# Staging buffers of the second batch's block combinations: splitting `eb` per block, the store to `b_d`, and the `d_bs` counts

A Trainium2 kernel in raw Bass, reviewed for correctness before it was run.

## The reference

~~~python
import numpy as np
import jax
import jax.numpy as jnp
def _softmax(x, axis=-1):
    return jax.nn.softmax(x, axis=axis)
def _gelu(x):
    return jax.nn.gelu(x, approximate=True)
def _silu(x):
    return jax.nn.silu(x)
def _sigmoid(x):
    return jax.nn.sigmoid(x)
def _layernorm(x, axis=-1, eps=1e-05):
    m = jnp.mean(x, axis=axis, keepdims=True)
    v = jnp.var(x, axis=axis, keepdims=True)
    return (x - m) / jnp.sqrt(v + eps)
def _scatter_add(tgt, idx, src, axis=0):
    return tgt.at[idx].add(src)
def _segment_sum(src, seg, n):
    return jax.ops.segment_sum(src, seg, n)
kernel_name = 'mk_seq_preln_d1_jaxref_r4_43890f'
def setup_inputs(seed: int=0):
    np.random.seed(seed)
    _w = jnp.asarray
    def _L0_attn_setup():
        import jax, jax.numpy as jnp
        import numpy as np
        HEADS = 32
        key = jax.random.key(seed)
        ks = jax.random.split(key, 5)
        H = 1024
        B, S = (2, 512)
        w_scale = 1.0 / np.sqrt(H)
        return {'x': jax.random.normal(ks[0], (B, S, H), dtype=jnp.float32), 'attn_qkvw': jax.random.normal(ks[1], (H, 3 * H), dtype=jnp.float32) * w_scale, 'attn_qkvb': jax.random.normal(ks[2], (3 * H,), dtype=jnp.float32) * 0.02, 'attn_ow': jax.random.normal(ks[3], (H, H), dtype=jnp.float32) * w_scale, 'attn_ob': jax.random.normal(ks[4], (H,), dtype=jnp.float32) * 0.02}
    _L0_attn_in = _L0_attn_setup()
    def _L0_ffn_setup():
        import jax, jax.numpy as jnp
        import numpy as np
        D = 1024
        F = 2752
        B, S = (4, 512)
        key = jax.random.key(seed)
        k_x, k_g, k_u, k_d = jax.random.split(key, 4)
        scale = 0.02
        return {'x': jax.random.normal(k_x, (B, S, D), dtype=jnp.float32), 'W_gate': jax.random.normal(k_g, (F, D), dtype=jnp.float32) * scale, 'W_up': jax.random.normal(k_u, (F, D), dtype=jnp.float32) * scale, 'W_down': jax.random.normal(k_d, (D, F), dtype=jnp.float32) * scale}
    _L0_ffn_in = _L0_ffn_setup()
    _d = {'L0_attn_x': _L0_attn_in['x'], 'L0_attn_attn_qkvw': _L0_attn_in['attn_qkvw'], 'L0_attn_attn_qkvb': _L0_attn_in['attn_qkvb'], 'L0_attn_attn_ow': _L0_attn_in['attn_ow'], 'L0_attn_attn_ob': _L0_attn_in['attn_ob'], 'L0_ffn_W_gate': _L0_ffn_in['W_gate'], 'L0_ffn_W_up': _L0_ffn_in['W_up'], 'L0_ffn_W_down': _L0_ffn_in['W_down']}
    _x0 = _d['L0_attn_x']
    _d['L0_attn_x'] = jax.random.normal(jax.random.fold_in(jax.random.key(seed), 1), (2, 1024, 1024), dtype=_x0.dtype)
    del _x0
    return _d
def reference(L0_attn_x, L0_attn_attn_qkvw, L0_attn_attn_qkvb, L0_attn_attn_ow, L0_attn_attn_ob, L0_ffn_W_gate, L0_ffn_W_up, L0_ffn_W_down):
    def _L0_attn_ref(x, attn_qkvw, attn_qkvb, attn_ow, attn_ob):
        import jax, jax.numpy as jnp
        import numpy as np
        HEADS = 32
        B, S, H = x.shape
        hd = H // HEADS
        scale = 1.0 / np.sqrt(hd)
        qkv = x @ attn_qkvw + attn_qkvb
        qkv = qkv.reshape(B, S, 3, HEADS, hd)
        q = jnp.transpose(qkv[:, :, 0], (0, 2, 1, 3))
        k = jnp.transpose(qkv[:, :, 1], (0, 2, 1, 3))
        v = jnp.transpose(qkv[:, :, 2], (0, 2, 1, 3))
        scores = jnp.einsum('bhqd,bhkd->bhqk', q, k) * scale
        probs = jax.nn.softmax(scores, axis=-1)
        ctx = jnp.einsum('bhqk,bhkd->bhqd', probs, v)
        ctx = jnp.transpose(ctx, (0, 2, 1, 3)).reshape(B, S, H)
        return ctx @ attn_ow + attn_ob
    def _L0_ffn_ref(x, W_gate, W_up, W_down):
        import jax, jax.numpy as jnp
        import numpy as np
        D = 1024
        F = 2752
        B, S = (4, 512)
        out_shape = x.shape[:-1] + (W_down.shape[0],)
        xt = x.reshape(-1, x.shape[-1])
        up = xt @ W_up.T
        gate = jax.nn.silu(xt @ W_gate.T)
        y = gate * up @ W_down.T
        return y.reshape(out_shape)
    x = L0_attn_x
    x = x + _L0_attn_ref(_layernorm(x, axis=-1), L0_attn_attn_qkvw, L0_attn_attn_qkvb, L0_attn_attn_ow, L0_attn_attn_ob)
    x = x + _L0_ffn_ref(_layernorm(x, axis=-1), L0_ffn_W_gate, L0_ffn_W_up, L0_ffn_W_down)
    return x
_drawn_inputs = setup_inputs
def setup_inputs(seed=0):
    import zlib
    import numpy as np
    out = dict(_drawn_inputs(seed))
    spreads = {}
    factors = {'L0_attn_attn_qkvb': 2.756, 'L0_attn_attn_ob': 2.815}
    for name, (base, spread) in spreads.items():
        noise = np.random.default_rng([zlib.crc32(name.encode()), seed]).standard_normal(out[name].shape)
        drawn = base * np.exp(spread * noise) if base else spread * noise
        out[name] = jnp.asarray(drawn.astype(out[name].dtype))
    for name, factor in factors.items():
        out[name] = (out[name] * factor).astype(out[name].dtype)
    return out
~~~

## The kernel before

This version read memory that it had not written, or went out of bounds:

~~~text
RuntimeError: Attempt to read data for sbuf tensor eb_133 (id: 102) accessed memory that's potentially conflicting with
  - el0_138 (line 571, 
~~~

Parts that the change does not touch are left out, as marked.

~~~python
import concourse.bass as bass
from concourse import mybir
from contextlib import ExitStack
B, S, H, HEADS, HD, F = 2, 1024, 1024, 32, 32, 2752
P = 128
KT = H // P
TT = S // P
NF = (F + P - 1) // P
FL = F - (NF - 1) * P
GH = 8
NG = HEADS // GH
ALL = B * HEADS
VW = 66
NPU = 5
LAG = 3
LEAD = 48
PACE = 3
AHEAD = 11
EPS = 1e-5
SCALE = HD ** -0.5
POOL_PL = (1, 4, 7, 10, 13)
NU = NF - 1
CH = NF // 2
DP = TT // 2 * B
AHEAD_G = 5
RING = 7
NW = 3 * NG
FIRST = [(0,), (1,), (2, 3), (4, 5), (6, 7)]
PARTS = [[(0, 0)], [(1, 1), (0, 1), (0, 0)], [(1, 1), (0, 1)], [(0, 1), (0, 0)], [(1, 1), (0, 1), (0, 0), (1, 0)], [(1, 0)], [(1, 1)]]
TAKEN = [0, 2, 4, 6, 8, 10, 11, 11, 11]
PLACE = [(0, 1, 2, 3, 4, 5, 6), (1, 2, 4)]
WHOLE = (0, 3, 5, 6)
# ... lines 33 to 383 left out
def feed_forward(step):
# ... lines 385 to 398 left out
    for m, at_, hi, lo in ((0, (NU - 1, 1), (NU - 1, 3), (NU - 1, 4)), (1, (NU - 1, 2), (NU - 1, 4), (NU - 1, 5)),
                           (2, (NU - 1, 4), (NU - 1, 6), (NU, 0))):
        then(*at_, ("bload", PLACE[1][m]))
        then(*hi, ("bhi", 1, m))
        then(*lo, ("blo", 1, m))
# ... lines 404 to 410 left out
    then(late - 1, 2, ("hsp", 2))
    for f, at_ in enumerate([(late - 2, 1)] * 4 + [(late - 2, 2)] * 4 + [(late - 2, 4)] * 3):
        then(*at_, ("tload", f))
    for f, at_ in enumerate([(late - 2, q) for q in (3, 3, 4, 4, 5, 5, 6, 6)] + [(late - 1, 0), (late - 1, 0), (late - 1, 1)]):
        then(*at_, ("tsp", f))
    ready = []
    for i, (u, q) in enumerate(order):
        want = needs[min(i + AHEAD_G, len(order) - 1)]
        for v in (want[0] - 1, want[0]):
# ... lines 420 to 514 left out
def of_block_of(b, q):
    return of_block(b, PLACE[b].index(q))
def of_down(q, j, n=0):
    return (0, 0, DP, 2 * DP, 4 * DP, 5 * DP, 6 * DP)[q] + (2 * j + n if q == 3 else j) + 1
# ... lines 519 to 539 left out
SEMS = ["d_const", "d_w", "g_wh", "v_wl", "p_tr", "a_xh", "v_xl", "v_st", "v_var", "a_sd", "v_rq", "v_n", "d_s", "v_ss",
# ... lines 541 to 543 left out
        "d_o0", "d_o1", "a_oh", "v_ol", "d_bo", "d_ct0", "d_ct1", "d_ct2", "d_xr0", "d_xr1", "d_xr2", "g_xr", "p_o", "v_o", "v_os",
        "d_ys0", "d_ys1", "d_ys2", "a_e", "v_e", "d_bs", "a_bh", "v_bl", "d_g0", "d_g1", "g_s", "a_gh", "v_gl",
        "p_g", "a_x", "v_po", "a_sl", "v_h", "g_hs", "v_ms", "g_t", "a_th", "v_tl", "a_sh", "v_sl", "a_dx", "v_dp", "g_y", "d_out", "p_y", "v_one"] + [f"d_x{t}" for t in range(4)] + [f"d_t{i}" for i in range(2 * CH)] + [f"d_a{q}" for q in range(7)]
SEMS += [f"d_b{q}" for q in range(7)] + [f"d_h{i}" for i in range(3)] + [f"d_yi{i}" for i in range(4)] + [f"d_n{t}" for t in range(TT)]
def program(nc, x, wqkv, bqkv, wo, bo, wgu, wt, wd, ident, out):
    f32, f32r = mybir.dt.float32, mybir.dt.float32r
    ALU, ACT, AX = mybir.AluOpType, mybir.ActivationFunctionType, mybir.AxisListType
    ctx = ExitStack()
    with ctx:
        s = {name: ctx.enter_context(nc.semaphore(name)) for name in SEMS}
        ps = [ctx.enter_context(nc.psum_tensor(f"ps{i}", [P, 512], f32)) for i in range(8)]
        def sb(name, shape, dt=f32):
            return ctx.enter_context(nc.sbuf_tensor(name, shape, dt))
# ... lines 557 to 565 left out
        mx = sb("mx", [P, 2, TT, 2])
        mm = sb("mm", [P, 2, TT])
        zt = [sb(f"zt{i}", [P, HD]) for i in range(2)]
        zone = nc.sbuf_base + (base - nc.sbuf_base) % 1024
        def at(name, kb, shape, dt=f32, start=None):
            return nc.alloc_sbuf_tensor_at(name, shape, dt, offset=(zone if start is None else start) + int(1024 * kb))
        wh = at("wh", 0, [P, 2, KT, 256], f32r)
        wl = at("wl", 16, [P, 2, KT, 256], f32r)
        wraw = at("wraw", 32, [P, KT, 256])
        stg = [at(f"stg{i}", 40 + 4 * i, [P, 2, 512], f32r) for i in range(2)]
        qst = [at(f"qst{i}", 48 + 8 * i, [98, S], f32r) for i in range(3)]
        kst = [at(f"kst{i}", 52 + 8 * i, [98, S], f32r) for i in range(3)]
        pu = [at(f"pu{i}", 72 + 4 * i, [P, 512]) for i in range(NPU)]
        pl = [at(f"pl{i}", 72 + 4 * i, [P, 512], f32r) for i in range(NPU)]
        ph = [at(f"ph{i}", 74 + 4 * i, [P, 512], f32r) for i in range(NPU)]
        uu = [at(f"uu{i}", 92 + 4 * i, [65, S]) for i in range(2)]
        mh = at("mh", 100, [TT, 2, P], f32r)
        ml = at("ml", 101, [TT, 2, P], f32r)
        vt = [at(f"vt{i}", (102, 118.5)[i], [P, TT, GH, VW], f32r) for i in range(2)]
        ca, cb, cr = ([at(f"{n}{i}", (135, 72)[i] + k, [P, 512]) for i in range(2)] for n, k in (("ca", 0), ("cb", 2), ("cr", 4)))
        ch, cl = ([at(f"{n}{i}", (135, 72)[i] + k, [P, 512], f32r) for i in range(2)] for n, k in (("ch", 2), ("cl", 4)))
        ln_x = [at(f"ln_x{i}", 80 + 4 * i, [P, H]) for i in range(4)]
        ln_n = [at(f"ln_n{i}", (40, 44, 120, 124)[i], [P, H]) for i in range(4)]
        ln_s = at("ln_s", 135, [P, H])
        turn = {1: [at(f"turn1_{t}", (145, 149, 141, 40, 44)[t % 5], [P, H]) for t in range(TT)],
                2: [at(f"turn2_{t}", 64 + 4 * (t % 2), [P, H]) for t in range(TT)],
                3: [at(f"turn3_{t}", 64 + 4 * (t % 2), [P, H]) for t in range(TT)]}
        ct = [at(f"ct{i}", (0, 8, 24)[i], [P, 2, KT, P], f32r) for i in range(3)]
        xr = [at(f"xr{i}", (145, 149, 44)[i], [P, H]) for i in range(3)]
        oraw = [at(f"oraw{i}", (32, 16)[i], [P, KT, 256]) for i in range(2)]
        bo_b = at("bo_b", 141, [P, H])
        eb = at("eb", 48, [P, 7, 4, P])
        eh = [at(f"eh{i}", kb, [P, 4, P], f32r) for i, kb in enumerate((62, 128, 130, 132))]
        el = [at(f"el{i}", 48 + 2 * q, [P, 4, P], f32r) for i, q in enumerate(WHOLE)]
        bq = [(72, None), (88, None), (104, None)] + [(16 * i, base) for i in range(4)]
        bh = [at(f"bh{q}", kb, [P, 4, 512], f32r, start) for q, (kb, start) in enumerate(bq)]
        bl = [at(f"bl{q}", kb + 8, [P, 4, 512], f32r, start) for q, (kb, start) in enumerate(bq)]
        braw = [at(f"braw{q}", kb + 8, [P, 4, 512], f32, start) for q, (kb, start) in enumerate(bq)]
        whole = [at(f"whole{q}", kb, [P, 4, 512]) for q, kb in enumerate((80, 96, 112, 120, 128, 48, 56))]
        graw = [at(f"graw{i}", 16 + 8 * i, [P, 2, KT, P]) for i in range(2)]
        gh = [at(f"gh{i}", (32, 36, 40, 8, 12, 0, 4)[i], [P, 4, P], f32r) for i in range(RING)]
        gl = [at(f"gl{i}", (34, 38, 42, 10, 14, 2, 6)[i], [P, 4, P], f32r) for i in range(RING)]
        gs = [[at(f"gs{i}_{n}", (136, 141)[i] + 2 * n, [P, 4, P]) for n in range(2)] for i in range(2)]
        gx, gu = (at(f"g{n}", kb, [P, 512]) for n, kb in zip("xu", (44, 46)))
        gy, gz = ([at(f"g{n}{i}", kb - 4 * i, [P, 512]) for i in range(2)] for n, kb in zip("yz", (149, 151)))
        hs = [at(f"hs{i}", 120 + 2 * i, [P, 512]) for i in range(4)]
        tq = [(88 + 4 * i, None) for i in range(8)] + [(16 + 4 * i, base) for i in range(4)] + [(4 * i, base) for i in range(4)] + [(32 + 4 * i, base) for i in range(6)]
        th = [at(f"th{i}", kb, [P, 512], f32r, start) for i, (kb, start) in enumerate(tq)]
        tl = [at(f"tl{i}", kb + 2, [P, 512], f32r, start) for i, (kb, start) in enumerate(tq)]
        traw = [at(f"traw{i}", kb + 2, [P, 512], f32, start) for i, (kb, start) in enumerate(tq)]
        tt = [[at(f"tt{i}_{n}", kb, [P, 512], f32, start) for n, (kb, start) in enumerate(places)]
              for i, places in enumerate([[(56, base), (58, base), (60, base)], [(62, base), (142, None), (144, None)],
                                                                                                [(120, None), (122, None), (124, None)]])]
        sh = [at(f"sh{i}", (48, 59, 128)[i], [P, CH, P], f32r) for i in range(3)]
        sl_ = [at(f"sl{i}", (53.5, 64.5, 82.5)[i], [P, CH, P], f32r) for i in range(3)]
        sraw = [at(f"sraw{i}", (53.5, 64.5, 82.5)[i], [P, CH, P]) for i in range(3)]
        blocks = {n: [at(f"block_{n}{j}", kb + 2 * j + (54 if n == "x" and j > 4 else 0), [P, 512]) for j in range(DP)] for n, kb in zip("xuyz", (72, 0, 16, 32))}
        yb = [at(f"yb{i}", (70, 146, 148, 153)[i], [P, 512]) for i in range(4)]
        def internal(name, shape):
            return nc.dram_tensor(name, shape, f32, kind="Internal").ap()
        q_d = internal("q_d", (2, B * H, S))
        k_d = internal("k_d", (2, B * H, S))
        c_d = internal("c_d", (2, B * H, S))
# ... lines 629 to 631 left out
        y_d = internal("y_d", (B, S, H))
        b_d = internal("b_d", (P, 11, 4, 512))
        a_d = internal("a_d", (B, 7, P, CH, S // 2))
        plan = schedule()
        def halves(half):
            return slice(512 * half, 512 * half + 512)
        def tile_of(t):
            return slice(P * t, P * t + P)
        def tile_at(m):
            return 4 * (m % 2) + m // 2
        def tr_bank(n, t, g):
            return ps[4 * (n - 2) + 2 * (t % 2) + g]
        def last_use(u, q):
            return of_product(u, q if u % NF < NU else q + 1)
        split_order = [(u, q) for u in range(B * NF) for q in range(operands(u))]
        def ring_free(n):
            return last_use(*split_order[n - RING]) if n >= RING else 0
        def bank_read(n):
            b, r = divmod(n, 7 * NU + 3)
            u, q = b * NF + min(r // 7, NU), r - 7 * min(r // 7, NU)
            if q == 0:
                return "a_x", u + 1
            return "v_po", of_sum(u, q - 1 if q < 3 or u % NF == NU else q)
        def gu_operand(u, q):
            raw, (s0, s1) = graw[u % 2], gs[u % 2]
            if u % NF == NU:
                return raw[:, 0, 4 * q:4 * q + 4, :]
            return (raw[:, 0, 0:4, :], s1[:, :, :], raw[:, 1, 0:4, :], s0[:, :, :], raw[:, 1, 4:8, :], raw[:, 0, 4:8, :], s1[:, :, :])[q]
        def block_raw(b, m):
            return (braw if b else whole)[PLACE[b][m]]
        def parts_of(n, i):
            return [eb[:, q, :, :] if n == 3 else whole[q][:, :, tile_of(i)] for q in range(7)]
        def block_free(b, q):
            return of_product(NF * b - 2, q) if q in (1, 2, 4) else of_product(NF * b - 1, {0: 0, 3: 1, 6: 1, 5: 2}[q])
        def slice_free(m):
            u = B * NF - 1
            return of_product(u - 1, (1, 1, 1, 1, 2, 2, 2, 2, 4, 4, 4)[m]) if m < CH else of_product(u, 2)
        def slice_loads(m):
            return sum(len(PARTS[q]) for q in range(m // CH % 2, m // CH + 1, 2))
        def slice_temps(m):
            return tt[(m - CH) % 3]
        def down_read(v):
            q, j = divmod(v, DP)
            return ("v_dp", of_down(q, j, 1)) if q else ("a_dx", j + 1)
        def pe_program(e):
            pe = Line(e, s)
            freed, groups = {}, 0
            a_free, scored = [("v_mx", 0), ("v_mx", 0)], 0
            def product3(dst, ah, al, bh, bl, k, last):
                e.matmul(dst, ah, bh, start=(k == 0), stop=False)
                e.matmul(dst, al, bh, start=False, stop=False)
                return e.matmul(dst, ah, bl, start=False, stop=last)
            for what, *at_ in plan:
                if what == "tr":
                    n, t, g = at_
                    if n == 1:
                        bk = ps[6 + groups % 2]
                        pe.wait_ge(*freed[groups % 2])
                        freed[groups % 2] = ("v_xl", of_tr(n, t, g))
                        groups += 1
                        src = turn[n][t]
                    elif n == 0:
                        bk = ps[2 * (t % 2) + g]
# ... lines 695 to 714 left out
                elif what == "v":
                    g, t, k = at_
                    if k == 0:
# ... lines 718 to 722 left out
                        pe.wait_ge("v_xl", of_tr(g // NG, t if g % NG == 0 else TT - 1, 1))
                    z, w = tile_of(t), 3 * g % 2
                    i = product3(ps[6 + nb][:, 0:256], xh[:, k, z], xl[:, k, z], wh[:, w, k, :], wl[:, w, k, :], k, k == KT - 1)
                    if k == KT - 1:
                        i.then_inc(s["p_v"], 1)
                elif what == "qk":
                    c, kind, half, k = at_
                    u = 3 * (c // 2) + 1 + kind
                    if k == 0:
# ... lines 732 to 736 left out
                        freed[nb] = ("v_ql", of_qk(c, kind, half))
                    cols, z = tile_of(c % 2), halves(half)
                    i = product3(ps[6 + nb][:, :], wh[:, u % 2, k, cols], wl[:, u % 2, k, cols], xh[:, k, z], xl[:, k, z], k, k == KT - 1)
                    if k == KT - 1:
                        i.then_inc(s["p_qk"], 1)
                elif what == "a":
# ... lines 743 to 747 left out
                    a_free[n] = ("v_mx", of_tile(j, t, half))
                    e.matmul(ps[2 + n][:, :], qst[j % 3][0:96, tile_of(t)], kst[j % 3][0:96, halves(half)],
                             start=True, stop=True).then_inc(s["p_a"], 1)
                elif what == "mrow":
# ... lines 752 to 758 left out
                elif what == "p":
# ... lines 760 to 764 left out
                    pe.wait_ge("a_ph", n - 2)
                    e.matmul(ps[(n - 1) % 2][:, :], kst[j % 3][:, tile_of(t)], qst[j % 3][:, halves(half)],
                             start=True, stop=True).then_inc(s["p_st"], 1)
                elif what == "ctx":
# ... lines 769 to 795 left out
                elif what == "g":
# ... lines 797 to 806 left out
                    else:
                        terms = [[(0, 0)], [(0, 3), (1, 6)], [(1, 5)]][q]
                    for i, (w, x_) in enumerate(terms):
                        r = of_operand(u, w)
                        pe.wait_ge("v_gl", r)
                        if b and x_ in WHOLE:
                            pe.wait_ge(f"d_b{x_}", 32)
                        else:
# ... lines 815 to 839 left out
        def act_program(e):
            act = Line(e, s)
            for what, *at_ in plan:
# ... lines 843 to 851 left out
                elif what == "trh":
# ... lines 853 to 859 left out
                    act.wait_ge("p_tr", of_tr(n, t, g))
                    e.activation(xh[:, 4 * g:4 * g + 4, tile_of(t)], bk[:, :].rearrange("p (k c) -> p k c", k=4), ACT.Copy).then_inc(s["a_xh"], 1)
                elif what == "vh":
                    g, t = at_
# ... lines 864 to 883 left out
                    j, t, half = at_
                    n = of_tile(j, t, half)
                    bk, sl = ps[(n - 1) % 2], (n - 1) % NPU
                    act.wait_ge("p_st", n)
                    act.wait_ge("p_pv", n - NPU)
                    e.activation(pu[sl][:, :], bk[:, :], ACT.Exp, scale=SCALE).then_inc(s["a_p"], 1)
                    e.activation(ph[sl][:, :], bk[:, :], ACT.Exp, scale=SCALE).then_inc(s["a_ph"], 1)
                elif what == "u":
                    j, half = at_
                    act.wait_ge("p_pv", of_tile(j, TT - 1, half))
                    act.wait_ge(f"d_u{j % 2}", 48 * (j // 2))
                    e.activation(uu[j % 2][:, halves(half)], ps[4 + half][0:65, :], ACT.Copy).then_inc(s["a_u"], 1)
                elif what == "ch":
                    c, half = at_
                    n = of_part(c, half)
                    i = int(n == 2 * B * KT)
                    act.wait_ge("g_cs", 2 * n)
                    bias = bqkv_c[:, 2 * KT + c % KT:2 * KT + c % KT + 1]
                    e.activation(ch[i][:, :], ca[i][:, :], ACT.Identity, bias=bias).then_inc(s["a_ch"], 1)
                elif what == "ohi":
                    i, n = at_
                    k, z = slice(2 * n, 2 * n + 2), slice(256 * i, 256 * i + 256)
                    act.wait_ge(f"d_o{i % 2}", 16 * (i // 2 + 1))
                    act.wait_ge("p_qk", of_qk(B * KT - 1, 1, i // 2))
                    act.wait_ge("p_v", of_v(B * NG - 1, TT - 1))
                    e.activation(xh[:, k, z], oraw[i % 2][:, k, :], ACT.Copy).then_inc(s["a_oh"], 1)
                elif what == "e":
                    n, i = at_
                    part = parts_of(n, i)
                    if n == 3:
                        act.wait_ge("v_bl", of_block(0, 6))
                        act.wait_ge("d_bs", 80 * i)
                    moves = ((0, 0, 0), (5, 0, 1), (2, 1, 0), (6, 1, 1))
                    for q, m, g in moves:
                        act.wait_ge("p_tr", of_tr(n, 2 * i + m, g))
                        src = tr_bank(n, m, g)[:, :].rearrange("p (k c) -> p k c", k=4)
                        to = eh[WHOLE.index(q)][:, :, :] if n == 3 and q in (5, 6) else part[q]
                        e.activation(to, src, ACT.Copy).then_inc(s["a_e"], 1)
                    if n == 3:
                        for k, q in enumerate((0, 3)):
                            act.wait_ge("v_e", of_pair(n, i) - 7)
                            e.activation(eh[k][:, :, :], part[q], ACT.Copy).then_inc(s["a_e"], 1)
                elif what == "bhi":
                    b, m = at_
                    q = PLACE[b][m]
                    if b:
                        act.wait_ge(f"d_b{q}", 16)
                        act.wait_ge("p_g", block_free(b, q))
                    else:
                        act.wait_ge("v_e", of_pair(2, 3))
                        act.wait_ge("p_o", of_o(B * TT - 1, 1) if q >= 3 else 0)
                    for i in range(2):
                        z = slice(2 * i, 2 * i + 2)
                        e.activation(bh[q][:, z, :], block_raw(b, m)[:, z, :], ACT.Copy).then_inc(s["a_bh"], 1)
                elif what == "gsp":
                    u, q = at_
                    n = of_operand(u, q) - 1
                    act.wait_ge(f"d_g{u % 2}", 16 * (u // 2 + 1))
                    if u % NF < NU and q in (1, 2, 3, 6):
                        act.wait_ge("g_s", of_weights(u, {1: 2, 2: 1, 3: 0, 6: 3}[q]))
                    act.wait_ge("p_g", ring_free(n))
                    if n < RING:
                        act.wait_ge("p_o", of_o(B * TT - (3, 1)[n > 4], 1))
# ... lines 947 to 983 left out
        def dve_program(e):
# ... lines 985 to 1001 left out
            for what, *at_ in plan:
# ... lines 1003 to 1049 left out
                elif what == "trl":
                    n, t, g = at_
                    bk = ps[6 + bank_of["tr", n, t, g]] if n == 1 else ps[2 * (t % 2) + g]
                    dve.wait_ge("a_xh", of_tr(n, t, g))
                    z, k = tile_of(t), slice(4 * g, 4 * g + 4)
                    e.tensor_tensor(xl[:, k, z], bk[:, :].rearrange("p (k c) -> p k c", k=4), xh[:, k, z], ALU.subtract).then_inc(s["v_xl"], 1)
                elif what == "wlo":
# ... lines 1057 to 1099 left out
                    sl = (n - 1) % NPU
                    if not on_pool(n - 1):
                        dve.wait_ge("a_ph", n)
                        e.tensor_tensor(pl[sl][:, :], pu[sl][:, :], ph[sl][:, :], ALU.subtract).then_inc(s["v_pl"], 1)
                elif what == "zinv":
                    c, = at_
                    dve.wait_ge(f"d_z{c % 2}", 16 * (c // 2 + 1))
                    e.reciprocal(zt[c % 2][:, :], zt[c % 2][:, :]).then_inc(s["v_r"], 1)
                elif what == "cl":
                    c, half = at_
                    n = of_part(c, half)
                    i = int(n == 2 * B * KT)
                    dve.wait_ge("a_ch", n)
                    bias = bqkv_c[:, 2 * KT + c % KT:2 * KT + c % KT + 1]
                    e.scalar_tensor_tensor(cl[i][:, :], ca[i][:, :], bias, ch[i][:, :], ALU.add, ALU.subtract).then_inc(s["v_cl"], 1)
                elif what == "olo":
                    i, n = at_
                    k, z = slice(2 * n, 2 * n + 2), slice(256 * i, 256 * i + 256)
                    dve.wait_ge("a_oh", i * 4 + n + 1)
                    e.tensor_tensor(xl[:, k, z], oraw[i % 2][:, k, :], xh[:, k, z], ALU.subtract).then_inc(s["v_ol"], 1)
                elif what == "osum":
                    n, half = at_
                    z = halves(half)
                    dve.wait_ge("p_o", of_o(n, half))
                    dve.wait_ge("g_xr", n + 1)
                    e.tensor_tensor(xr[n % 3][:, z], ps[6 + bank_of["o", n, half]][:, :], xr[n % 3][:, z], ALU.add).then_inc(s["v_o"], 1)
                elif what == "e":
                    n, i = at_
                    first, copied = of_pair(n, i - 1) if i else 16 * (n - 2), of_pair_hi(n, i - 1) if i else 16 * (n - 2)
                    part = parts_of(n, i)
                    b12, b21, b22 = (tr_bank(n, m, g)[:, :].rearrange("p (k c) -> p k c", k=4) for m, g in ((1, 0), (0, 1), (1, 1)))
                    dve.wait_ge("d_bs", 80 * i if n == 3 else 0)
                    dve.wait_ge("p_tr", of_tr(n, 2 * i + 1, 1))
                    dve.wait_ge("a_e", copied + 3)
                    e.tensor_tensor(part[3], b12, part[0], ALU.subtract).then_inc(s["v_e"], 1)
                    dve.wait_ge("a_e", copied + 4)
                    e.tensor_tensor(part[2], b22, part[2], ALU.subtract).then_inc(s["v_e"], 1)
                    dve.wait_ge("v_e", first + 1)
                    e.tensor_tensor(part[1], b22, part[3], ALU.subtract).then_inc(s["v_e"], 1)
                    dve.wait_ge("v_e", first + 3)
                    e.scalar_tensor_tensor(part[4], b21, -1.0, part[1], ALU.mult, ALU.add).then_inc(s["v_e"], 1)
                    if n == 3:
                        e.tensor_tensor(el[2][:, :, :], b21, eh[2][:, :, :], ALU.subtract).then_inc(s["v_e"], 1)
                        e.tensor_tensor(el[3][:, :, :], b22, eh[3][:, :, :], ALU.subtract).then_inc(s["v_e"], 1)
                        for k, q in enumerate((0, 3)):
                            dve.wait_ge("a_e", copied + 5 + k)
                            e.tensor_tensor(el[k][:, :, :], part[q], eh[k][:, :, :], ALU.subtract).then_inc(s["v_e"], 1)
                elif what == "blo":
                    b, m = at_
                    q = PLACE[b][m]
                    for i in range(2):
                        z = slice(2 * i, 2 * i + 2)
                        dve.wait_ge("a_bh", of_block(b, m) - 1 + i)
                        e.tensor_tensor(bl[q][:, z, :], block_raw(b, m)[:, z, :], bh[q][:, z, :], ALU.subtract).then_inc(s["v_bl"], 1)
                elif what == "gsp":
                    u, q = at_
                    n = of_operand(u, q) - 1
                    dve.wait_ge("a_gh", n + 1)
                    e.tensor_tensor(gl[n % RING][:, :, :], gu_operand(u, q), gh[n % RING][:, :, :], ALU.subtract).then_inc(s["v_gl"], 1)
                elif what == "g":
                    u, q = at_
                    if q == 0:
                        continue
# ... lines 1163 to 1165 left out
                    if u % NF == NU:
                        dve.wait_ge("a_x", u + 1)
                        if q == 1:
                            dve.wait_ge("v_h", of_hidden(u - 1, 1))
                            dve.wait_ge("g_hs", 4 * (u // 2))
                            for i, (to, a) in enumerate(((gy[u % 2], 5), (gz[u % 2], 4))):
                                dve.wait_ge(f"d_a{a}", 16 * (u // 2))
                                e.memset(to[0:P - FL, :], 0.0).then_inc(s["v_ms"], 1)
# ... lines 1174 to 1330 left out
        def sp_program(e):
# ... lines 1332 to 1335 left out
            for what, *at_ in plan:
                if what == "xload":
                    t, = at_
                    sp.wait_ge("v_n", of_norm(0, t - 4) if t >= 4 else 0)
                    copy(ln_x[t % 4][:, :], x[0, tile_of(t), :], f"d_x{t % 4}")
                    if t == 1:
                        copy(idt[:, :], ident, "d_const")
                        copy(bqkv_c[:, :], bqkv, "d_const")
                elif what == "sload":
                    t, = at_
                    sp.wait_ge("v_ss", t)
                    copy(ln_s[:, :], x[1, tile_of(t), :], "d_s")
                elif what == "nload":
                    n, t = at_
                    if n == 1:
                        if t in (3, 4):
                            sp.wait_ge(f"d_stg{t - 3}", 32 * (of_qk(KT - 1, 1, 1) // 2))
                        elif t > 4:
                            sp.wait_ge("p_tr", of_tr(1, t - 5, 1))
                        src = x[1, tile_of(t), :]
                    else:
                        if t >= 2:
# ... lines 1358 to 1371 left out
                        else:
                            for i in range(3):
                                sp.wait_ge(f"d_ys{i}", 16 * len(range(i, B * TT, 3)))
                        src = y_d[n - 2, tile_of(tile_at(t)), :]
                    copy(turn[n][t][:, :], src, f"d_n{t}")
                elif what == "wload":
# ... lines 1378 to 1381 left out
                elif what == "qkst":
# ... lines 1383 to 1386 left out
                    for part in range(2):
                        copy((q_d, k_d)[kind][part, tile_of(c), halves(half)], stg[sl][:, part, :], f"d_stg{sl}")
                elif what == "stack":
                    j, = at_
# ... lines 1391 to 1394 left out
                    rows = slice(HD * j, HD * j + HD)
                    for r, (qp, kp) in enumerate(((0, 0), (0, 1), (1, 0))):
                        copy(qst[j % 3][HD * r:HD * r + HD, :], q_d[qp, rows, :], f"d_st{j % 3}")
                        copy(kst[j % 3][HD * r:HD * r + HD, :], k_d[kp, rows, :], f"d_st{j % 3}")
# ... lines 1399 to 1419 left out
                elif what == "cin":
                    c, half = at_
                    n = of_part(c, half)
                    i, z, q = int(n == 2 * B * KT), tile_of(c), halves(half)
                    sp.wait_ge(f"d_r{c % 2}", 16 * (c // 2 + 1))
                    if i:
# ... lines 1426 to 1433 left out
                elif what == "cst":
                    c, half = at_
                    n = of_part(c, half)
                    i, z, q = int(n == 2 * B * KT), tile_of(c), halves(half)
                    sp.wait_ge("v_cl", n)
                    copy(n_d[0, z, q], ch[i][:, :], "d_cs")
# ... lines 1440 to 1452 left out
                elif what == "ctload":
                    n, = at_
                    b, t = divmod(n, TT)
                    if n < 3:
                        sp.wait_ge("p_qk", of_qk(B * KT - 1, int(n > 0), 1))
                        sp.wait_ge("p_v", of_v(B * NG - 1, TT - 1))
                    else:
                        sp.wait_ge("p_o", of_o(n - 3, 1))
                    sp.wait_ge("d_cs", 32 * of_part(KT * b + KT - 1, 1))
                    for part in range(2):
                        src = n_d[part, H * b:H * b + H, tile_of(t)].rearrange("(k p) c -> p k c", p=P)
                        copy(ct[n % 3][:, part, :, :], src, f"d_ct{n % 3}")
                elif what == "xrload":
                    n, = at_
                    b, t = divmod(n, TT)
                    if n >= 3:
                        sp.wait_ge(f"d_ys{n % 3}", 16 * (n // 3))
                        sp.wait_ge("v_os", n - 2)
                    elif n == 2:
                        for i in range(2):
                            sp.wait_ge(f"d_stg{i}", 32 * (of_qk(B * KT - 1, 1, 1) // 2))
                    else:
                        sp.wait_ge("p_tr", of_tr(1, TT - 1, 1))
                    copy(xr[n % 3][:, :], x[b, tile_of(t), :], f"d_xr{n % 3}")
                elif what == "ystore":
                    n, = at_
                    b, t = divmod(n, TT)
                    sp.wait_ge("v_o", of_o(n, 1))
                    copy(y_d[b, tile_of(t), :], xr[n % 3][:, :], f"d_ys{n % 3}")
                elif what == "bst":
                    n, i = at_
                    sp.wait_ge("a_e", of_pair_hi(n, i))
                    sp.wait_ge("v_e", of_pair(n, i))
                    copy(b_d[:, 0:7, :, tile_of(i)], eb[:, :, :, :], "d_bs")
                    for k in range(4):
                        copy(b_d[:, 7 + k, :, tile_of(i)], eh[k][:, :, :], "d_bs")
                elif what == "bload":
                    q, = at_
                    sp.wait_ge("d_bs", 80 * 4)
                    sp.wait_ge("p_g", block_free(1, q))
                    copy(braw[q][:, :, :], b_d[:, q, :, :], f"d_b{q}")
                    if q in WHOLE:
                        copy(bh[q][:, :, :], b_d[:, 7 + WHOLE.index(q), :, :], f"d_b{q}")
                elif what == "gin":
                    u, = at_
                    if u >= 2:
                        sp.wait_ge("v_gl", of_operand(u - 2, operands(u - 2) - 1))
                    elif u:
                        sp.wait_ge("p_o", of_o(B * TT - 2, 1))
                    else:
                        sp.wait_ge("v_ol", 16)
                    if u % NF < NU:
                        copy(graw[u % 2][:, :, :, :], wgu[u % NF // 2 + CH * (u % 2)], f"d_g{u % 2}")
                    else:
                        copy(graw[u % 2][:, 0, :, :], wt, f"d_g{u % 2}")
                elif what == "ast":
                    g, = at_
                    b, f = divmod(g, CH)
                    for half in range(2):
                        sp.wait_ge("v_h", of_hidden(2 * g + 1, half))
                    sp.wait_ge("v_ms", 2 * (b + (f == CH - 1)))
                    for q, src in ((0, gy[0]), (5, gy[1]), (4, gz[1])):
                        copy(a_d[b, q, :, f, :], src[:, :], f"d_a{q}")
                    for q, n in ((3, 0), (2, 1), (1, 2), (6, 3)):
                        sp.wait_ge("g_hs", 4 * g + n + 1)
                        copy(a_d[b, q, :, f, :], hs[n][:, :], f"d_a{q}")
                elif what == "hin":
                    v, = at_
                    q, j = divmod(v, DP)
                    b, i = divmod(j, TT // 2)
                    sp.wait_ge(f"d_a{q}", 16 * CH * (b + 1))
                    if v >= 3:
                        sp.wait_ge("p_y", v - 2)
                    elif v == 2:
                        sp.wait_ge("p_g", of_product(B * NF - 1, 0))
                    else:
                        sp.wait_ge("d_bs", 80 * 4)
                    copy(sraw[v % 3][:, :, :], a_d[b, q, :, :, tile_of(i)], f"d_h{v % 3}")
                elif what == "tload":
                    m, = at_
                    q, f = divmod(m, CH)
                    a = m % (2 * CH)
                    if q >= 2:
                        sp.wait_ge("p_y", DP * (q - 1))
                    else:
                        sp.wait_ge("p_g", slice_free(m))
                    if len(PARTS[q]) > 1:
                        sp.wait_ge("g_t", of_combined(m - 3))
                        for i in (3, 2, 1, 6, 4, 5, 0):
                            sp.wait_ge(f"d_a{i}", 16 * CH * B)
                    for n, (fh, nh) in enumerate(PARTS[q]):
                        to = slice_temps(m)[n - 1] if n else traw[a]
                        copy(to[:, :], wd[tile_of(f + CH * fh), halves(nh)], f"d_t{a}")
                elif what == "yin":
                    block, j = at_
                    n = of_y_part(block, j) - 1
                    (b, i), (t, nh) = divmod(j, TT // 2), {"x": (0, 0), "u": (0, 1), "y": (4, 0), "z": (4, 1)}[block]
                    sp.wait_ge("g_y", n - 3 if n >= 4 else 0)
                    copy(yb[n % 4][:, :], y_d[b, tile_of(i + t), halves(nh)], f"d_yi{n % 4}")
                elif what == "out":
                    block, j = at_
                    (b, i), (t, nh) = divmod(j, TT // 2), {"x": (0, 0), "u": (0, 1), "y": (4, 0), "z": (4, 1)}[block]
                    if block in "zy":
                        sp.wait_ge("g_y", of_y_part(block, j))
                    else:
                        sp.wait_ge("v_dp", of_down({"x": 5, "u": 6}[block], j))
                    copy(out[b, tile_of(i + t), halves(nh)], blocks[block][j][:, :], "d_out")
            sp.wait_ge("d_out", 16 * 4 * DP)
        bank_of = {}
# ... lines 1562 to 1579 left out
def kernel(L0_attn_x, L0_attn_attn_qkvw, L0_attn_attn_qkvb, L0_attn_attn_ow, L0_attn_attn_ob,
# ... lines 1581 to 1601 left out
    args = [nc.dram_tensor(f"in_{n}", a.shape, mybir.dt.from_np(a.dtype), kind="ExternalInput").ap() for n, a in arrays.items()]
    args.append(nc.dram_tensor("out_0", (B, S, H), mybir.dt.float32, kind="ExternalOutput").ap())
# ... lines 1604 to 1607 left out
~~~

## The change

For the second batch, seven combinations of transposed blocks are built in SBUF, stored to `b_d`, and loaded back once the first batch's operands are free. Blocks 0, 3, 5 and 6 are split into high and low parts on the spot, and each low part takes over the place of its raw block. The single `eb` tensor becomes seven tensors, so the store reads blocks 1, 2 and 4 from `eb` and the low parts from `el`, the tensor that wrote them. Eleven stores per step now count 176 on `d_bs`, and the waits follow.

~~~diff
--- before.py
+++ after.py
@@ -593,9 +593,9 @@
         ct = [at(f"ct{i}", (0, 8, 24)[i], [P, 2, KT, P], f32r) for i in range(3)]
         xr = [at(f"xr{i}", (145, 149, 44)[i], [P, H]) for i in range(3)]
         oraw = [at(f"oraw{i}", (32, 16)[i], [P, KT, 256]) for i in range(2)]
         bo_b = at("bo_b", 141, [P, H])
-        eb = at("eb", 48, [P, 7, 4, P])
+        eb = [at(f"eb{q}", 48 + 2 * q, [P, 4, P]) for q in range(7)]
         eh = [at(f"eh{i}", kb, [P, 4, P], f32r) for i, kb in enumerate((62, 128, 130, 132))]
         el = [at(f"el{i}", 48 + 2 * q, [P, 4, P], f32r) for i, q in enumerate(WHOLE)]
         bq = [(72, None), (88, None), (104, None)] + [(16 * i, base) for i in range(4)]
         bh = [at(f"bh{q}", kb, [P, 4, 512], f32r, start) for q, (kb, start) in enumerate(bq)]
@@ -659,9 +659,9 @@
             return (raw[:, 0, 0:4, :], s1[:, :, :], raw[:, 1, 0:4, :], s0[:, :, :], raw[:, 1, 4:8, :], raw[:, 0, 4:8, :], s1[:, :, :])[q]
         def block_raw(b, m):
             return (braw if b else whole)[PLACE[b][m]]
         def parts_of(n, i):
-            return [eb[:, q, :, :] if n == 3 else whole[q][:, :, tile_of(i)] for q in range(7)]
+            return [eb[q][:, :, :] if n == 3 else whole[q][:, :, tile_of(i)] for q in range(7)]
         def block_free(b, q):
             return of_product(NF * b - 2, q) if q in (1, 2, 4) else of_product(NF * b - 1, {0: 0, 3: 1, 6: 1, 5: 2}[q])
         def slice_free(m):
             u = B * NF - 1
@@ -911,9 +911,9 @@
                     n, i = at_
                     part = parts_of(n, i)
                     if n == 3:
                         act.wait_ge("v_bl", of_block(0, 6))
-                        act.wait_ge("d_bs", 80 * i)
+                        act.wait_ge("d_bs", 176 * i)
                     moves = ((0, 0, 0), (5, 0, 1), (2, 1, 0), (6, 1, 1))
                     for q, m, g in moves:
                         act.wait_ge("p_tr", of_tr(n, 2 * i + m, g))
                         src = tr_bank(n, m, g)[:, :].rearrange("p (k c) -> p k c", k=4)
@@ -1127,9 +1127,9 @@
                     n, i = at_
                     first, copied = of_pair(n, i - 1) if i else 16 * (n - 2), of_pair_hi(n, i - 1) if i else 16 * (n - 2)
                     part = parts_of(n, i)
                     b12, b21, b22 = (tr_bank(n, m, g)[:, :].rearrange("p (k c) -> p k c", k=4) for m, g in ((1, 0), (0, 1), (1, 1)))
-                    dve.wait_ge("d_bs", 80 * i if n == 3 else 0)
+                    dve.wait_ge("d_bs", 176 * i if n == 3 else 0)
                     dve.wait_ge("p_tr", of_tr(n, 2 * i + 1, 1))
                     dve.wait_ge("a_e", copied + 3)
                     e.tensor_tensor(part[3], b12, part[0], ALU.subtract).then_inc(s["v_e"], 1)
                     dve.wait_ge("a_e", copied + 4)
@@ -1482,14 +1482,16 @@
                 elif what == "bst":
                     n, i = at_
                     sp.wait_ge("a_e", of_pair_hi(n, i))
                     sp.wait_ge("v_e", of_pair(n, i))
-                    copy(b_d[:, 0:7, :, tile_of(i)], eb[:, :, :, :], "d_bs")
-                    for k in range(4):
+                    for q in PLACE[1]:
+                        copy(b_d[:, q, :, tile_of(i)], eb[q][:, :, :], "d_bs")
+                    for k, q in enumerate(WHOLE):
+                        copy(b_d[:, q, :, tile_of(i)], el[k][:, :, :], "d_bs")
                         copy(b_d[:, 7 + k, :, tile_of(i)], eh[k][:, :, :], "d_bs")
                 elif what == "bload":
                     q, = at_
-                    sp.wait_ge("d_bs", 80 * 4)
+                    sp.wait_ge("d_bs", 176 * 4)
                     sp.wait_ge("p_g", block_free(1, q))
                     copy(braw[q][:, :, :], b_d[:, q, :, :], f"d_b{q}")
                     if q in WHOLE:
                         copy(bh[q][:, :, :], b_d[:, 7 + WHOLE.index(q), :, :], f"d_b{q}")
@@ -1525,9 +1527,9 @@
                         sp.wait_ge("p_y", v - 2)
                     elif v == 2:
                         sp.wait_ge("p_g", of_product(B * NF - 1, 0))
                     else:
-                        sp.wait_ge("d_bs", 80 * 4)
+                        sp.wait_ge("d_bs", 176 * 4)
                     copy(sraw[v % 3][:, :, :], a_d[b, q, :, :, tile_of(i)], f"d_h{v % 3}")
                 elif what == "tload":
                     m, = at_
                     q, f = divmod(m, CH)
~~~

## The check

The check is the build for the chip, then a run in the instruction-level simulator with its race detector on. The run must end, and the outputs must be finite and agree with the reference within bounds. The ways it can end:

A. it passes
B. a data race: two accesses to the same memory (SBUF, PSUM or DRAM) that nothing orders, a PSUM bank conflict among them
C. a semaphore race: a wait that different increments can meet, or an increment or clear that is not ordered with a wait and can change what the wait sees
D. deadlock or hang: instructions wait on each other for ever, whether the build finds the cycle, the simulator stops, or the run times out
E. NaN or inf turns up in an output or on the way
F. wrong values: finite, but they differ from the reference by more than the check allows
G. a read of memory that was never written or still holds another tile's data, or an access out of bounds
H. the build refuses the kernel: no space, an operand or instruction that the hardware rules do not allow, or a check of the builder such as low-precision accumulation
I. the chip stops the program with an error

## The review, before the run

**Layout.** One `[P, 4, P]` fp32 block is 2 KiB per partition, so `eb[q]` at `48 + 2 * q` fills 48 to 62 KiB as before. `el` lies at 48, 54, 58 and 60, exactly over `eb[0]`, `eb[3]`, `eb[5]` and `eb[6]`. `eb[1]`, `eb[2]` and `eb[4]` overlap no `el`. `eh` at 62, 128, 130 and 132 is clear of them.

**Ownership inside step "e", n = 3.**
- ACT writes `eb[0]` and `eb[2]`, and sends blocks 5 and 6 to `eh[2]` and `eh[3]`.
- DVE writes `eb[3]`, `eb[2]`, `eb[1]` and `eb[4]`, then `el[2]` and `el[3]` over bytes whose `eb` is never read.
- `el[0]` and `el[1]` are formed in place from `part[0]` and `part[3]`, after `a_e` reaches `copied + 5 + k`. ACT has finished its read of `part[q]` and its write of `eh[k]` by then.
- On the next trip ACT rewrites `eb[0]` and DVE rewrites `eb[3]` before either is read. Safe.

**Store.** `PLACE[1]` is (1, 2, 4) and `WHOLE` is (0, 3, 5, 6), so `b_d` slots 0 to 6 are each written once and slots 7 to 10 take `eh`. `el[k]` goes to slot `WHOLE[k]`, which matches its definition. The read that failed before is now made through the owning tensor.

**Counts.** 3 + 4 + 4 = 11 DMAs at 16 each give 176. ACT and DVE wait `176 * i` before step i, and `bload` and `hin` wait `176 * 4` = 704. Step i+1 cannot store before all of step i has landed, so later completions cannot fill an earlier count. `bst` waits for both `of_pair_hi` and `of_pair`, which cover the final `el` writes. Every `d_bs` wait shown was changed.

**Dtype.** `el` is f32r going to an fp32 DRAM tensor, as `eh`, `stg` and `ch` already do through `copy`. Safe.

**Least trusted: the load back.** `braw[q]` and `bl[q]` are separate tensors at the same address, `kb + 8`. `bload` still runs `copy(braw[q][:, :, :], b_d[:, q, :, :], f"d_b{q}")` for every q.

For q in (1, 2, 4), `blo` reads `braw` and writes `bl` in place, so `bl` owns the bytes again before PE reads them. For q in `WHOLE` there is no `blo`: its second-batch entries use only `PLACE[1]`. The DMA puts the finished low part into `braw[q]`, `bh[q]` is loaded directly, and for that block PE waits only `pe.wait_ge(f"d_b{x_}", 32)`.

`product3` needs an f32r low operand. The matmul line is not shown, but the natural operand is `bl[x_]`, the same as for the first batch. `bl[0]` was last written by the first batch's `blo`, and `braw0` has since overwritten the same 8 KiB. A read through `bl0` would then touch bytes owned by `braw0`. That is the pattern just removed from `eb` and `el`, one stage later.

At such a read the simulator judges by the tensor that last wrote the bytes, so correct bytes and ordering would not help. Only a hidden operand choice, such as a bitcast of `braw[x_]`, would avoid it. Loading into `bl[q]` for `WHOLE` would close it, and the change does not do so.

**Other checks.** `block_free(1, q)` maps 0, 3, 6 and 5 to products 0, 1, 1 and 2 of the remainder unit, matching the terms shown. Reuse of 48 to 64 KiB by `sh` and `sraw` sits behind the 704 wait. The extra DMAs on SP add no new wait edge. The algebra after this point has not been reached by the preceding run, so wrong values remain possible.

Chances: A 24%, B 4%, C 1%, D 2%, E 1%, F 6%, G 60%, H 2%, I 0%.

Forecast: G

## The result

The version read memory that it had not written, or went out of bounds.

~~~text
RuntimeError: Attempt to read data for sbuf tensor bl0_155 (id: 124) accessed memory that's potentially conflicting with
  - braw0_162 (line 571, 
~~~

## The repair

A later version passed the same check. Against the failing version:

~~~diff
--- before.py
+++ after.py
@@ -1486,19 +1486,19 @@
                     for q in PLACE[1]:
                         copy(b_d[:, q, :, tile_of(i)], eb[q][:, :, :], "d_bs")
                     for k, q in enumerate(WHOLE):
                         copy(b_d[:, q, :, tile_of(i)], el[k][:, :, :], "d_bs")
                         copy(b_d[:, 7 + k, :, tile_of(i)], eh[k][:, :, :], "d_bs")
                 elif what == "bload":
                     q, = at_
                     sp.wait_ge("d_bs", 176 * 4)
                     sp.wait_ge("p_g", block_free(1, q))
-                    copy(braw[q][:, :, :], b_d[:, q, :, :], f"d_b{q}")
+                    copy((bl if q in WHOLE else braw)[q][:, :, :], b_d[:, q, :, :], f"d_b{q}")
                     if q in WHOLE:
                         copy(bh[q][:, :, :], b_d[:, 7 + WHOLE.index(q), :, :], f"d_b{q}")
                 elif what == "gin":
                     u, = at_
                     if u >= 2:
                         sp.wait_ge("v_gl", of_operand(u - 2, operands(u - 2) - 1))
                     elif u:
                         sp.wait_ge("p_o", of_o(B * TT - 2, 1))
                     else:
~~~

## Why

**The fault.** `bl[q]` and `braw[q]` are two tensors over the same bytes. Both are made at `kb + 8` from the same `bq` entry with shape `[P, 4, 512]`. For q = 0 the entry is `(72, None)`, so both cover 80 to 88 KiB past `zone`.

In the first batch `blo` writes `bl[0]`, since `PLACE[0]` lists all seven blocks. The simulator then takes those bytes to belong to `bl0`. For the second batch `bload` runs `copy(braw[q][:, :, :], b_d[:, q, :, :], f"d_b{q}")` for every q it is given. With q = 0 that write hands the bytes to `braw0`.

Nothing hands them back. The second batch's `blo` takes its block from `PLACE[1]`, which is (1, 2, 4), so no `blo` writes `bl[0]`, `bl[3]`, `bl[5]` or `bl[6]` again. The low part is already finished when it arrives from `b_d`, and for such a block the product waits `pe.wait_ge(f"d_b{x_}", 32)`, besides its wait on `v_gl` for the weights. The next read of `bl0` meets bytes owned by `braw0`, which is the message: tensor `bl0_155` conflicts with `braw0_162`.

The matmul line of that branch is left out, and the printed part of the message names no instruction. That PE makes the read is inferred from the wait on `d_b{x_}` for `x_ in WHOLE`.

**Relation to the change.** The `copy` into `braw[q]` is the same on both sides of the diff. The version before stopped earlier, when a read of `eb` met bytes owned by `el0`. The change removed that conflict, and this run got past it: `bload` waits `176 * 4` on `d_bs`, so the stores of all four steps had completed. The second conflict, of the same kind, was then reached.

**The repair.** Its only changed line makes the destination `(bl if q in WHOLE else braw)[q]`. For blocks 0, 3, 5 and 6 the DMA now writes the tensor that is read later. Blocks 1, 2 and 4 still load into `braw`, and their `blo` writes `bl` in place before the product.

The address, the size, the semaphore and the count of 32 per `WHOLE` block are unchanged. The repair therefore makes the declared owner agree with the reader; it moves no data and adds no ordering. Since the load into these bytes was intended, this is the proper correction of the name and hides no lost value.

**What stays open.** The run stopped at block 0. That blocks 3, 5 and 6 would have failed in the same way follows from the code and was not run. How the left-out `copy` helper treats an f32r destination is not shown, but the repaired version passed.

## On a chip

In the printed code, nothing but the checker is seen to object to this load: `braw[q]` and `bl[q]` name the same bytes with 4-byte elements, the finished low part lands there, and the product waits for both loads on `d_b{x_}`. This rests on the printed layout and waits; no run on a chip is shown.

## The review in hindsight

The review was right. It did not stop at the aliased pair that the change repaired, but followed the stored low part to its next stop. The deciding step was to ask who writes `bl[q]` for `WHOLE` in the second batch: "For q in `WHOLE` there is no `blo`: its second-batch entries use only `PLACE[1]`." From this it drew "A read through `bl0` would then touch bytes owned by `braw0`", which is the pair of tensors in the message.

It marked the one inference it needed, that the left-out matmul takes `bl[x_]`, and named what would refute it. Its suggested cure, "Loading into `bl[q]` for `WHOLE`", is what the repair does.

## What to carry to other kernels

When several tensors are declared over one address, list for each read which of those names wrote the bytes last; the simulator can refuse a read through another name, as it did here, even where the bytes and the order are right. When a processing step is dropped for some blocks, such as an in-place split that also passed the bytes from the raw name to the final one, the load must write the name that is read later. After curing one conflict of this kind, follow the same data through its store and load back, because the first error stops the run before the later ones show.
